# A change to a kernel

A Trainium2 kernel in Tile for eight cores. Each change is traced through the code before it is run; then its result is given, and at the end why.

## The reference

~~~python
import numpy as np
import jax
import jax.numpy as jnp
def _softmax(x, axis=-1):
    return jax.nn.softmax(x, axis=axis)
def _gelu(x):
    return jax.nn.gelu(x, approximate=True)
def _silu(x):
    return jax.nn.silu(x)
def _sigmoid(x):
    return jax.nn.sigmoid(x)
def _layernorm(x, axis=-1, eps=1e-5):
    m = jnp.mean(x, axis=axis, keepdims=True)
    v = jnp.var(x, axis=axis, keepdims=True)
    return (x - m) / jnp.sqrt(v + eps)
def _scatter_add(tgt, idx, src, axis=0):
    return tgt.at[idx].add(src)
def _segment_sum(src, seg, n):
    return jax.ops.segment_sum(src, seg, n)
kernel_name = 'mk_adj_preln_d2_adj_128_77babb'
def setup_float32(seed: int = 0):
    np.random.seed(seed)
    _w = jnp.asarray
    def _rec_inputs():
        import jax
        import jax.numpy as jnp
        _gk = jax.random.key(0)
        x = 7.22e-05 + 1 * jax.random.normal(jax.random.fold_in(_gk, 1), (8, 2048, 128), jnp.float32)
        _a = jax.random.bernoulli(jax.random.fold_in(_gk, 2), 0.0078125, (2048, 2048))
        _a = jnp.logical_or(_a, jnp.swapaxes(_a, -1, -2))
        _a = jnp.logical_or(_a, jnp.eye(2048, dtype=bool))
        _af = _a.astype(jnp.float32)
        _af = _af * jax.random.uniform(jax.random.fold_in(_gk, 3), (2048, 2048), jnp.float32, 0.05, 0.000976562)
        adj = _af
        return x, adj
    x, adj = _rec_inputs()
    def _L0_gnn_setup():
        import jax, jax.numpy as jnp
        import numpy as np
        B, N, F_IN, F_OUT, ORDERS = (32, 2048, 128, 128, 2)
        NUM_MATRICES = 2 * ORDERS + 1
        def _cheb_hops(x0, A, orders):
            hops = []
            x1 = jnp.einsum('bnf,nw->bwf', x0, A)
            hops.append(x1)
            xk_1, xk_2 = (x1, x0)
            for _ in range(2, orders + 1):
                x2 = 2.0 * jnp.einsum('bnf,nw->bwf', xk_1, A) - xk_2
                hops.append(x2)
                xk_1, xk_2 = (x2, xk_1)
            return hops
        key = jax.random.key(0)
        k1, k2, k3, k4, k5 = jax.random.split(key, 5)
        X = jax.random.normal(k1, (B, N, F_IN), dtype=jnp.float32)
        A1 = jax.random.uniform(k2, (N, N), dtype=jnp.float32) * (2.0 / N)
        A2 = jax.random.uniform(k3, (N, N), dtype=jnp.float32) * (2.0 / N)
        stdv = 1.0 / np.sqrt(F_OUT)
        Theta1 = jax.random.uniform(k4, (F_IN * NUM_MATRICES, F_OUT), dtype=jnp.float32, minval=-stdv, maxval=stdv)
        bias = jax.random.uniform(k5, (F_OUT,), dtype=jnp.float32, minval=-stdv, maxval=stdv)
        return {'X': X, 'A1': A1, 'A2': A2, 'Theta1': Theta1, 'bias': bias}
    _L0_gnn_all = _L0_gnn_setup()
    _L0_gnn_in = {k: v for k, v in _L0_gnn_all.items() if k in ('Theta1', 'bias', )}
    del _L0_gnn_all
    def _L1_gnn_setup():
        import jax, jax.numpy as jnp
        import numpy as np
        B, N, F_IN, F_OUT = (4, 4096, 128, 128)
        NEG_SLOPE = 0.2
        EDGE_PROB = 0.05
        key = jax.random.key(0)
        kx, ka, kw, ks, kd = jax.random.split(key, 5)
        x = jax.random.normal(kx, (B, N, F_IN), dtype=jnp.float32)
        a = (jax.random.uniform(ka, (N, N)) < EDGE_PROB).astype(jnp.float32)
        a = a.at[jnp.arange(N), jnp.arange(N)].set(1.0)
        bw = float(np.sqrt(6.0 / (F_IN + F_OUT)))
        w = jax.random.uniform(kw, (F_IN, F_OUT), minval=-bw, maxval=bw, dtype=jnp.float32)
        ba = float(np.sqrt(6.0 / (1 + F_OUT)))
        a_src = jax.random.uniform(ks, (F_OUT,), minval=-ba, maxval=ba, dtype=jnp.float32)
        a_dst = jax.random.uniform(kd, (F_OUT,), minval=-ba, maxval=ba, dtype=jnp.float32)
        return {'x': x, 'a': a, 'w': w, 'a_src': a_src, 'a_dst': a_dst}
    _L1_gnn_all = _L1_gnn_setup()
    _L1_gnn_in = {k: v for k, v in _L1_gnn_all.items() if k in ('w', 'a_src', 'a_dst', )}
    del _L1_gnn_all
    return {
        "x": x,
        "adj": adj,
        "L0_gnn_Theta1": _L0_gnn_in["Theta1"],
        "L0_gnn_bias": _L0_gnn_in["bias"],
        "L1_gnn_w": _L1_gnn_in["w"],
        "L1_gnn_a_src": _L1_gnn_in["a_src"],
        "L1_gnn_a_dst": _L1_gnn_in["a_dst"],
    }
def reference_float32(x, adj, L0_gnn_Theta1, L0_gnn_bias, L1_gnn_w, L1_gnn_a_src, L1_gnn_a_dst):
    import jax
    import jax.numpy as jnp
    def _L0_gnn_ref(X, A1, A2, Theta1, bias):
        import jax, jax.numpy as jnp
        import numpy as np
        B, N, F_IN, F_OUT, ORDERS = (32, 2048, 128, 128, 2)
        NUM_MATRICES = 2 * ORDERS + 1
        def _cheb_hops(x0, A, orders):
            hops = []
            x1 = jnp.einsum('bnf,nw->bwf', x0, A)
            hops.append(x1)
            xk_1, xk_2 = (x1, x0)
            for _ in range(2, orders + 1):
                x2 = 2.0 * jnp.einsum('bnf,nw->bwf', xk_1, A) - xk_2
                hops.append(x2)
                xk_1, xk_2 = (x2, xk_1)
            return hops
        xs = [X] + _cheb_hops(X, A1, ORDERS) + _cheb_hops(X, A2, ORDERS)
        x = jnp.stack(xs, axis=2)
        b, n = (X.shape[0], X.shape[1])
        x = x.reshape(b, n, -1)
        out = jax.nn.relu(x @ Theta1 + bias)
        return out
    def _L1_gnn_ref(x, a, w, a_src, a_dst):
        import jax, jax.numpy as jnp
        import numpy as np
        B, N, F_IN, F_OUT = (4, 4096, 128, 128)
        NEG_SLOPE = 0.2
        EDGE_PROB = 0.05
        h = jnp.einsum('bnf,fo->bno', x, w)
        e_src = jnp.einsum('bno,o->bn', h, a_src)
        e_dst = jnp.einsum('bno,o->bn', h, a_dst)
        e = jax.nn.leaky_relu(e_src[:, :, None] + e_dst[:, None, :], negative_slope=NEG_SLOPE)
        mask = (a > 0)[None, :, :]
        e = jnp.where(mask, e, -jnp.inf)
        alpha = jax.nn.softmax(e, axis=-1)
        out = jnp.einsum('bij,bjo->bio', alpha, h)
        return out
    h = jnp.maximum(_layernorm(x, axis=-1), 0.0)
    x = x + _L0_gnn_ref(h, adj, adj, L0_gnn_Theta1, L0_gnn_bias)
    h = jnp.maximum(_layernorm(x, axis=-1), 0.0)
    x = x + _L1_gnn_ref(h, adj, L1_gnn_w, L1_gnn_a_src, L1_gnn_a_dst)
    return x
_drawn_inputs = setup_float32
def setup_float32(seed=0):
    import zlib
    import numpy as np
    out = dict(_drawn_inputs(seed))
    spreads = {}
    factors = {}
    for name, (base, spread) in spreads.items():
        noise = np.random.default_rng([zlib.crc32(name.encode()), seed]).standard_normal(out[name].shape)
        drawn = base * np.exp(spread * noise) if base else spread * noise
        out[name] = jnp.asarray(drawn.astype(out[name].dtype))
    for name, factor in factors.items():
        out[name] = (out[name] * factor).astype(out[name].dtype)
    return out
def setup_inputs():
    return {k: jnp.asarray(v).astype(jnp.bfloat16) for k, v in setup_float32(0).items()}
def reference(**inputs):
    out = reference_float32(**{k: v.astype(jnp.float32) for k, v in inputs.items()})
    return jax.tree.map(lambda v: v.astype(jnp.bfloat16), out)
~~~

## The kernel

This version passes the check below.

~~~python
from concourse import mybir, bass, libnrt
A = mybir.AluOpType
AF = mybir.ActivationFunctionType
BF = mybir.dt.bfloat16
F32 = mybir.dt.float32
E = mybir.EngineType
BIG = -3e38
NEG = {(1, 0)}
NB = 16
EPS = 1e-5
SAFE = 13.0
def input_shard_spec():
    return {"x": (("core_a", "core_b", "hbm"), None, None)}
def route(arm, dst_rank):
    lg = arm.logical - arm.logical % 8 + dst_rank
    lg %= libnrt.TRN2_NUM_CORES_PER_NODE
    pd = libnrt.logical_to_physical_core_id(lg, arm.node_id_4, trn_type="TRN2")
    ps = arm.pa.phys
    pa = libnrt.PhysicalAddress.from_phys(pd)
    assert pd // 8 == ps // 8
    return pa, libnrt.get_dma_mask_from_physical(ps, pd)
def arrivals(arm, dst_rank):
    n = 0
    base = arm.logical - arm.logical % 8
    pd = libnrt.logical_to_physical_core_id((base + dst_rank) % 128, arm.node_id_4, trn_type="TRN2")
    for r in range(1, 8):
        ps = libnrt.logical_to_physical_core_id((base + r) % 128, arm.node_id_4, trn_type="TRN2")
        n += libnrt.get_dma_mask_from_physical(ps, pd).bit_count()
    return n
def kernel(tc, ins, outs):
    nc = tc.nc
    x, adj = ins["x"], ins["adj"]
    out = outs[0]
    pid = nc.partition_id()
    def rows(ap):
        return ap.rearrange("(c p t) f -> p c t f", c=4, t=4)
    evd = nc.dram_tensor("evd", [4, 8, 128, 512], BF)
    groups = [list(range(8))]
    with tc.sbuf_pool(name="sb", bufs=1) as sb, tc.sbuf_pool(name="wk", bufs=3) as wk, \
            tc.psum_pool(name="pp", bufs=2) as pp:
        xs = sb.tile([128, NB, 128], BF, name="xs")
        a2 = [sb.tile([128, 2, 2048], BF, name=f"a{k}") for k in range(NB // 2)]
        a = [a2[k // 2][:, k % 2, :] for k in range(NB)]
        th = sb.tile([128, 5, 128], BF, name="th")
        wext = sb.tile([128, 129], BF, name="wext")
        bias = sb.tile([128, 128], BF, name="bias")
        nc.vector.memset(bias[:], 0.0)
        zer = sb.tile([128, 512], BF, name="zer")
        nc.vector.memset(zer[:], 0.0)
        one0 = sb.tile([128, 128], BF, name="one0")
        nc.vector.memset(one0[:], 0.0)
        nc.vector.memset(one0[0:1, :], 1.0)
        asd = sb.tile([128, 2, 128], BF, name="asd")
        for c in range(4):
            nc.sync.dma_start(out=xs[:, 4 * c:4 * c + 4, :], in_=rows(x[0])[:, c])
        av = rows(adj)
        for k in range(NB):
            nc.sync.dma_start(out=a[k], in_=av[:, k // 4, k % 4])
            if k == 13:
                nc.sync.dma_start(out=th[:], in_=ins["L0_gnn_Theta1"].rearrange("(m f) o -> f m o", m=5))
        nc.sync.dma_start(out=wext[:, 0:128], in_=ins["L1_gnn_w"][:, :])
        nc.sync.dma_start(out=bias[0:1, :], in_=ins["L0_gnn_bias"].rearrange("(a f) -> a f", a=1))
        nc.sync.dma_start(out=asd[:, 0, :], in_=ins["L1_gnn_a_src"].rearrange("(a f) -> a f", a=1).to_broadcast([128, 128]))
        nc.sync.dma_start(out=asd[:, 1, :], in_=ins["L1_gnn_a_dst"].rearrange("(a f) -> a f", a=1).to_broadcast([128, 128]))
        own = sb.tile([128, 2048], BF, name="own")
        nc.sync.dma_start(out=own[:], in_=adj.rearrange("(s t) w -> s t w", t=4)[bass.ds((pid // 4 + 2) * 128, 128), bass.ds(pid % 4, 1), :]
                          .rearrange("s a w -> s (a w)"))
        idn = sb.tile([128, 128], BF, name="idn")
        nc.gpsimd.memset(idn[:], 0.0)
        nc.gpsimd.affine_select(out=idn[:], in_=idn[:], pattern=[[-1, 128]], compare_op=A.not_equal,
                                fill=1.0, base=0, channel_multiplier=1)
        mone = sb.tile([128, 1], F32, name="mone")
        nc.gpsimd.memset(mone[:], -1.0)
        epst = sb.tile([128, 1], F32, name="epst")
        nc.gpsimd.memset(epst[:], EPS)
        def layernorm(src, dst, nd):
            n = src.shape[1]
            st = wk.tile([128, 4, 6], F32, name="st")
            mv = wk.tile([128, 4, 2], F32, name="mv")
            for t in range(n):
                nc.vector.bn_stats(st[:, t, :], src[:, t, :])
                nc.vector.bn_aggr(mv[:, t, :], st[:, t, :])
            rs = wk.tile([128, 4], F32, name="rs")
            nc.scalar.activation(rs[:, 0:n], mv[:, 0:n, 1], AF.Ln, bias=epst[:])
            nc.scalar.activation(rs[:, 0:n], rs[:, 0:n], AF.Exp, scale=-0.5)
            if nd < n:
                nm = wk.tile([128, 4], F32, name="nm")
                nc.vector.scalar_tensor_tensor(nm[:, nd:n], mv[:, nd:n, 0], -1.0, rs[:, nd:n], A.mult, A.mult)
            if nd:
                tmp = wk.tile([128, 4, 128], BF, name="lnt", bufs=2)
                for t in range(nd):
                    nc.vector.tensor_scalar(tmp[:, t, :], src[:, t, :], mv[:, t, 0:1], rs[:, t:t + 1], A.subtract, A.mult)
                nc.vector.tensor_scalar(dst[:, 0:nd, :], tmp[:, 0:nd, :], 0.0, None, A.max)
            for t in range(nd, n):
                nc.scalar.activation(dst[:, t, :], src[:, t, :], AF.Relu, bias=nm[:, t:t + 1], scale=rs[:, t:t + 1])
        nc.scalar.preload_act_table_set("natural_log_exp_and_others")
        h0 = [sb.tile([128, 4, 128], BF, name=f"h0_{c}") for c in range(4)]
        h0T = [sb.tile([128, 8, 128], BF, name=f"h0T_{c}") for c in range(2)]
        with tc.manual_schedule(engines={mybir.EngineType.Activation}):
            for c in range(4):
                layernorm(xs[:, 4 * c:4 * c + 4, :], h0[c][:], 4 if c == 0 else 2)
        t24 = wk.tile([128, 128], F32, name="t24", bufs=1)
        nc.vector.tensor_tensor(t24[:], th[:, 2, :], th[:, 4, :], A.add)
        thA = sb.tile([128, 128], BF, name="thA")
        nc.vector.tensor_tensor(thA[:], th[:, 0, :], t24[:], A.subtract)
        thB = sb.tile([128, 128], BF, name="thB")
        nc.vector.tensor_tensor(thB[:], th[:, 1, :], th[:, 3, :], A.add)
        thC = sb.tile([128, 128], BF, name="thC")
        nc.vector.tensor_scalar(thC[:], t24[:], 2.0, None, A.mult)
        mA = [[sb.tile([128, 4, 512], BF, name=f"mA{jc}{ic}") for ic in range(2)] for jc in range(4)]
        mB = [sb.tile([128, 8, 512], BF, name=f"mB{jc}") for jc in range(4)]
        wv = [a[k].rearrange("p (c q t) -> p c t q", c=4, t=4) for k in range(NB)]
        wo = own[:].rearrange("p (c q t) -> p c t q", c=4, t=4)
        p1T = [sb.tile([128, 512], BF, name=f"p1T{c}") for c in range(4)]
        p1v = [p1T[c][:].rearrange("p (q t) -> p t q", t=4) for c in range(4)]
        with tc.psum_pool(name="p1", bufs=1) as p1:
            acc = [p1.tile([128, 512], F32, name=f"acc{q}") for q in range(4)]
            for w in range(10):
                nc.tensor.matmul(acc[w % 4][:], lhsT=zer[:, 0:128], rhs=zer[:], start=True, stop=True)
            for k in range(NB):
                for q in range(4):
                    nc.tensor.matmul(acc[q][:], lhsT=h0[k // 4][:, k % 4, :], rhs=a[k][:, 512 * q:512 * q + 512],
                                     start=(k == 0), stop=(k == NB - 1))
                if k < 8 and k % 2 == 1:
                    for jc in range(4):
                        pt = pp.tile([128, 4, 256], BF, name="pt")
                        for t in range(4):
                            for kk in range(2):
                                nc.tensor.transpose(pt[:, t, 128 * kk:128 * kk + 128], wv[k - 1 + kk][:, jc, t, :], idn[:])
                        i0 = 128 * ((k - 1) % 4)
                        neg = (jc, k // 4) in NEG
                        nc.vector.tensor_scalar(mA[jc][k // 4][:, :, i0:i0 + 256], pt[:], 0.0, BIG if neg else None,
                                                A.is_le if neg else A.is_gt, *([A.mult] if neg else []))
                if k in (9, 11):
                    h = (k - 9) // 2
                    pt = pp.tile([128, 8, 128], BF, name="pt")
                    for j in range(8):
                        nc.tensor.transpose(pt[:, j, :], h0[2 * h + j // 4][:, j % 4, :], idn[:])
                    nc.scalar.copy(h0T[h][:], pt[:])
            ms = tc.manual_schedule(engines={E.PE, E.DVE, E.Activation, E.Pool})
            ms.__enter__()
            evac = [nc.vector.tensor_copy, nc.scalar.copy]
            Z = h0
            pz = [None] * 4
            def zB(c):
                pz[c] = pp.tile([128, 4, 128], F32, name="pz") if c < 2 else p1.tile([128, 4, 128], F32, name=f"pz{c}", tag=f"acc{c - 2}")
                for t in range(4):
                    nc.tensor.matmul(pz[c][:, t, :], lhsT=h0T[c // 2][:, 4 * (c % 2) + t, :], rhs=thB[:], start=(t == 0), stop=False,
                                     skip_group_check=True)
            def zC(c):
                for t in range(4):
                    nc.tensor.matmul(pz[c][:, t, :], lhsT=p1v[c][:, t, :], rhs=thC[:], start=False, stop=True,
                                     skip_group_check=True)
                evac[c % 2](Z[c][:], pz[c][:])
            own_t = []
            def own_half(h):
                pt = pp.tile([128, 8, 128], BF, name="pt")
                for j in range(8):
                    nc.tensor.transpose(pt[:, j, :], wo[:, 2 * h + j // 4, j % 4, :], idn[:])
                own_t.append(pt)
            for q in range(4):
                evac[q % 2](p1T[q][:], acc[q][:])
            zB(0)
            zB(1)
            own_half(0)
            zC(0)
            zC(1)
            zB(2)
            zB(3)
            zC(2)
            zC(3)
        cc_cm = tc.collective(replica_groups=groups, shared_outs=[m[:] for m in mB] + [evd[:, :, :, :]], sems=8)
        cc = cc_cm.__enter__()
        mo = [sb.tile([128, 512], BF, name=f"mo{jc}") for jc in range(4)]
        def bcast(jc):
            nc.vector.tensor_scalar(mo[jc][:].rearrange("p (a b) -> p a b", a=4), own_t[jc // 2][:, 4 * (jc % 2):4 * (jc % 2) + 4, :], 0.0, None, A.is_gt)
            cc.remote_dma_broadcast_einops(mB[jc][:], mo[jc][:], remote_sem=cc.sems[jc], repeat="R p f -> S p R f")
        bcast(0)
        bcast(1)
        wa = sb.tile([128, 2], F32, name="wa")
        for q in range(2):
            tmp = wk.tile([128, 128], F32, name="wtmp", bufs=1)
            nc.vector.tensor_tensor(tmp[:], wext[:, 0:128], asd[:, q, :], A.mult)
            nc.vector.reduce_sum(wa[:, q:q + 1], tmp[:], axis=mybir.AxisListType.X)
        wsb = sb.tile([128, 128], BF, name="wsb")
        nc.vector.memset(wsb[:], 1.0)
        wsq = sb.tile([128, 4], BF, name="wsq")
        nc.vector.tensor_tensor(wsq[:, 0:2], wa[:], wa[:], A.mult)
        safe = sb.tile([128, 1], F32, name="safe")
        unsafe = sb.tile([128, 1], mybir.dt.int32, name="unsafe")
        flag = []
        def guard():
            pf = pp.tile([128, 2], F32, name="pf", tag="pt")
            nc.tensor.matmul(pf[:], lhsT=wsb[:], rhs=wsq[:, 0:2], start=True, stop=True)
            nc.vector.reduce_sum(safe[:], pf[:], axis=mybir.AxisListType.X)
            nc.vector.tensor_scalar(safe[:], safe[:], SAFE, None, A.is_le)
            nc.vector.tensor_scalar(unsafe[:], safe[:], -1.0, 1.0, A.mult, A.add)
            nc.vector.tensor_scalar(wa[:], wa[:], safe[:], None, A.mult)
            nc.vector.tensor_scalar(wext[:, 0:128], wext[:, 0:128], safe[:], None, A.mult)
            nc.vector.tensor_copy(wext[:, 128:129], wa[:, 1:2])
            nc.vector.tensor_scalar(wsb[:], wsb[:], wa[:, 0:1], None, A.mult)
            flag.append(nc.values_load(unsafe[0:1, 0:1], min_val=0, max_val=1))
        x1all = sb.tile([128, NB, 128], F32, name="x1")
        x1 = [x1all[:, 4 * c:4 * c + 4, :] for c in range(4)]
        hh = [sb.tile([128, 4, 129], BF, name=f"hh{c}") for c in range(4)]
        dq = [sb.tile([128, 4], F32, name=f"dq{c}") for c in range(4)]
        dv = [sb.tile([128, 4], F32, name=f"dv{c}") for c in range(4)]
        r = own[:].rearrange("p (a b) -> p a b", a=4)
        h2T = [p1T[c][:].rearrange("p (a b) -> p a b", a=4) for c in range(4)]
        pzs, lns, sd = {}, {}, {}
        def hop2(g, lo, hi):
            c, h = g // 2, g % 2
            if lo == 0:
                pzs[g] = pp.tile([128, 2, 128], F32, name="pz")
            for m in range(lo, hi):
                t, k = 2 * h + m // 18, m % 18
                o = pzs[g][:, m // 18, :]
                if k < NB:
                    nc.tensor.matmul(o, lhsT=wv[k][:, c, t, :], rhs=Z[k // 4][:, k % 4, :], start=(k == 0), stop=False)
                elif k == NB:
                    nc.tensor.matmul(o, lhsT=h0T[c // 2][:, 4 * (c % 2) + t, :], rhs=thA[:], start=False, stop=False)
                else:
                    nc.tensor.matmul(o, lhsT=one0[:], rhs=bias[:], start=False, stop=True)
        def xv(g):
            return x1[g // 2][:, 2 * (g % 2):2 * (g % 2) + 2, :]
        def post1(g):
            nc.vector.scalar_tensor_tensor(xv(g), pzs[g][:], 0.0, xs[:, 2 * g:2 * g + 2, :], A.max, A.add)
            st = wk.tile([128, 4, 6], F32, name="st")
            mv = wk.tile([128, 4, 2], F32, name="mv")
            for t in range(2):
                nc.vector.bn_stats(st[:, t, :], xv(g)[:, t, :])
            for t in range(2):
                nc.vector.bn_aggr(mv[:, t, :], st[:, t, :])
            rs = wk.tile([128, 4], F32, name="rs")
            lns[g] = mv, rs
        def post1b(g):
            mv, rs = lns[g]
            nc.scalar.activation(rs[:, 0:2], mv[:, 0:2, 1], AF.Ln, bias=epst[:])
            nc.scalar.activation(rs[:, 0:2], rs[:, 0:2], AF.Exp, scale=-0.5)
        def post2(g):
            mv, rs = lns[g]
            nm = wk.tile([128, 4], F32, name="nm")
            nc.vector.scalar_tensor_tensor(nm[:, 0:2], mv[:, 0:2, 0], -1.0, rs[:, 0:2], A.mult, A.mult)
            h2 = wk.tile([128, 2, 128], BF, name="h2", bufs=3)
            for t in range(2):
                nc.scalar.activation(h2[:, t, :], xv(g)[:, t, :], AF.Relu, bias=nm[:, t:t + 1], scale=rs[:, t:t + 1])
            lns[g] = h2
        def post3(g):
            c, h = g // 2, g % 2
            pt = pp.tile([128, 2, 128], BF, name="pt")
            for t in range(2):
                nc.tensor.transpose(pt[:, t, :], lns[g][:, t, :], idn[:])
            nc.scalar.copy(h2T[c][:, 2 * h:2 * h + 2, :], pt[:])
        def post4(g):
            c, h = g // 2, g % 2
            b = slice(2 * h, 2 * h + 2)
            ps = pp.tile([128, 258], F32, name="ps", tag="pt")
            for t in range(2):
                nc.tensor.matmul(ps[:, 256 + t:257 + t], lhsT=h2T[c][:, 2 * h + t, :], rhs=wext[:, 128:129], start=True, stop=True)
            nc.tensor.matmul(ps[:, 0:256], lhsT=wsb[:], rhs=h2T[c][:, b, :].rearrange("p a b -> p (a b)"), start=True, stop=True)
            ph = pp.tile([128, 2, 128], F32, name="ph", tag="pt")
            for t in range(2):
                nc.tensor.matmul(ph[:, t, :], lhsT=h2T[c][:, 2 * h + t, :], rhs=wext[:, 0:128], start=True, stop=True)
            nc.scalar.activation(dq[c][:, b], ps[:, 256:258], AF.Exp, scale=0.8)
            nc.scalar.activation(r[:, c, 256 * h:256 * h + 256], ps[:, 0:256], AF.Exp, scale=0.8)
            nc.scalar.activation(dv[c][:, b], ps[:, 256:258], AF.Exp, scale=0.2)
            sd[g] = ph
        def post5(g, act=False):
            c, h = g // 2, g % 2
            for t in range(2):
                o, v = hh[c][:, 2 * h + t, 0:128], dv[c][:, 2 * h + t:2 * h + t + 1]
                if act or t == 1:
                    nc.scalar.activation(o, sd[g][:, t, :], AF.Copy, scale=v)
                else:
                    nc.vector.tensor_scalar(o, sd[g][:, t, :], v, None, A.mult)
            nc.scalar.copy(hh[c][:, 2 * h:2 * h + 2, 128], dv[c][:, 2 * h:2 * h + 2])
        spare = []
        def mask(jc, j0, j1, ic):
            if ic < 2:
                return mA[jc][ic][:, j0:j1, :]
            return mB[jc][:, 4 * (ic - 2):4 * (ic - 2) + 4, 128 * j0:128 * j1].rearrange("p i (j b) -> p i j b", j=j1 - j0)
        def ts(jc, j0, j1, ics, b0=None, b1=None, h=None):
            nj, ni = j1 - j0, len(ics)
            if h is None:
                if spare:
                    tt = spare.pop().rearrange("p a b -> p (a b)")
                elif ni == 2:
                    tt = wk.tile([128, 4096], BF, name="tw", bufs=1)[:]
                else:
                    tt = wk.tile([128, 2048], BF, name="tt", bufs=4)[:]
                tt = tt[:, 0:nj * ni * 512]
                if ics[0] < 2:
                    tt = tt.rearrange("p (j n w) -> p j n w", j=nj, n=ni)
                else:
                    tt = tt.rearrange("p (i j b) -> p i j b", i=4 * ni, j=nj)
                h = {"tt": tt}
                for n, ic in enumerate(ics):
                    h[ic] = mask(jc, j0, j1, ic), tt[:, :, n, :] if ics[0] < 2 else tt[:, 4 * n:4 * n + 4]
            tt = h["tt"]
            rr = r[:, ics[0]:ics[-1] + 1, :].rearrange("p a b -> p (a b)")
            if ics[0] >= 2:
                rr = rr.rearrange("p (i b) -> p i b", b=128)
            for t in range(j0 if b0 is None else b0, j1 if b1 is None else b1):
                o = tt[:, t - j0].rearrange("p n w -> p (n w)") if ics[0] < 2 else tt[:, :, t - j0, :]
                nc.vector.tensor_scalar(o, rr, dq[jc][:, t:t + 1], 1.0, A.mult, A.max)
            return h
        zed = {}
        def zs(jc, ics, b0=0, b1=4, h=None):
            h = ts(jc, 0, 4, ics, 0, 0) if h is None else h
            for t in range(b0, b1):
                nc.scalar.activation(h["tt"][:, :, t, :], r[:, ics[0]:ics[-1] + 1, :].rearrange("p a (i b) -> p (a i) b", b=128),
                                     AF.Relu, scale=dq[jc][:, t:t + 1], bias=mone[:])
            for ic in ics:
                zed[jc, ic] = h[ic][1]
            return h
        def tm(h, ic, eng=None, b=None, z=False):
            m, w = h[ic]
            if b is not None:
                m, w = (m[:, b], w[:, b]) if ic < 2 else (m[:, :, b], w[:, :, b])
            (eng or nc.vector).tensor_tensor(w if z else m, m, w, A.mult)
        def acc_mask(h, ic):
            m, w = h[ic]
            nc.gpsimd.dma_start(out=w, in_=m, accum_op=A.add)
        def relu(h, ic, act=True):
            m, w = h[ic]
            if act:
                nc.scalar.activation(m, w, AF.Relu)
            else:
                nc.vector.tensor_scalar(m, w, 0.0, None, A.max)
        def P(jc, jb, ic, ib):
            if ic < 2:
                return mA[jc][ic][:, jb, 128 * ib:128 * ib + 128]
            return mB[jc][:, 4 * (ic - 2) + ib, 128 * jb:128 * jb + 128]
        pg = {}
        done = {}
        def gat(ic, jcs, p2):
            if ic not in pg:
                pool, tag = [(p2, "pg0"), (p2, "pg1"), (pp, "pz"), (pp, "pt")][ic]
                pg[ic] = [pool.tile([128, 2, 129], F32, name=f"pg{ic}_{h}", tag=tag) for h in range(2)]
                done[ic] = 0
            for jc in jcs:
                jc, z = jc if isinstance(jc, tuple) else (jc, False)
                done[ic] += 1
                for jb in range(4):
                    for t in range(4):
                        nc.tensor.matmul(pg[ic][t // 2][:, t % 2, :], lhsT=zed[jc, ic][:, t, jb, :] if z else P(jc, jb, ic, t),
                                         rhs=hh[jc][:, jb, :],
                                         start=(done[ic] == 1 and jb == 0 and t % 2 == 0),
                                         stop=(done[ic] == (4 if ic < 2 else 6) and jb == 3), skip_group_check=True)
        res = {}
        tmps = {}
        def fin1(ic):
            tmps[ic] = wk.tile([128, 4, 128], F32, name="fint", bufs=1)
            rc = wk.tile([128, 4], F32, name="rc")
            for h in range(2):
                nc.vector.reciprocal(rc[:, 2 * h:2 * h + 2], pg[ic][h][:, :, 128])
                for t in range(2):
                    b = 2 * h + t
                    nc.scalar.activation(tmps[ic][:, b, :], pg[ic][h][:, t, 0:128], AF.Copy, scale=rc[:, b:b + 1])
        def fin2(ic):
            res[ic] = wk.tile([128, 4, 128], BF, name="res", bufs=4)
            nc.vector.tensor_tensor(res[ic][:], tmps[ic][:], x1[ic][:], A.add)
        def fin(ic):
            res[ic] = wk.tile([128, 4, 128], BF, name="res", bufs=4)
            rc = wk.tile([128, 4], F32, name="rc")
            for h in range(2):
                nc.vector.reciprocal(rc[:, 2 * h:2 * h + 2], pg[ic][h][:, :, 128])
                for t in range(2):
                    b = 2 * h + t
                    nc.vector.scalar_tensor_tensor(res[ic][:, b, :], pg[ic][h][:, t, 0:128], rc[:, b:b + 1],
                                                   x1[ic][:, b, :], A.mult, A.add)
        def slow():
            wide = [a2[k][:].rearrange("p a b -> p (a b)") for k in range(NB // 2)]
            d, e, ng = [wide[k].bitcast(F32) for k in range(3)]
            hs = wide[3][:, 0:2048].rearrange("p (k f) -> p k f", f=128)
            ar = wide[3][:, 2048:4096]
            pe = wide[4][:, 0:2048]
            pT = wide[4][:, 2048:4096].rearrange("p (k f) -> p k f", f=128)
            w0 = wide[5][:, 0:128]
            wr = wide[5][:, 128:256]
            ones = wide[5][:, 256:384]
            ws = wide[5][:, 384:385]
            aa = wide[6][:, 0:256].rearrange("p (q f) -> p q f", q=2)
            v2 = wide[7].bitcast(F32)
            tmp, wv2, sc, mx = v2[:, 0:128], v2[:, 128:130], v2[:, 130:130 + NB], v2[:, 150:152]
            nc.sync.dma_start(out=w0, in_=ins["L1_gnn_w"][:, :])
            for q, n in enumerate(["L1_gnn_a_src", "L1_gnn_a_dst"]):
                nc.sync.dma_start(out=aa[:, q, :], in_=ins[n].rearrange("(a f) -> a f", a=1).to_broadcast([128, 128]))
                nc.vector.tensor_tensor(tmp, w0, aa[:, q, :], A.mult)
                nc.vector.reduce_sum(wv2[:, q:q + 1], tmp, axis=mybir.AxisListType.X)
            nc.vector.tensor_copy(ws, wv2[:, 0:1])
            nc.vector.memset(ones, 1.0)
            nc.vector.tensor_scalar(wr, ones, wv2[:, 1:2], None, A.mult)
            for c in range(4):
                p = pp.tile([128, 4, 128], F32, name="pd", tag="pt")
                nc.tensor.matmul(p[:].rearrange("p a b -> p (a b)"), lhsT=wr, rhs=h2T[c][:, :, :].rearrange("p a b -> p (a b)"), start=True, stop=True)
                nc.vector.tensor_copy(d.rearrange("p (c q t) -> p c t q", c=4, t=4)[:, c], p[:])
                p = pp.tile([128, 4, 128], F32, name="pd", tag="pt")
                for t in range(4):
                    nc.tensor.matmul(p[:, t, :], lhsT=h2T[c][:, t, :], rhs=w0, start=True, stop=True)
                nc.vector.tensor_copy(hs[:, 4 * c:4 * c + 4, :], p[:])
            pv = pe.rearrange("p (c q t) -> p c t q", c=4, t=4)
            p = pp.tile([128, NB], F32, name="pc", tag="pt")
            for k in range(NB):
                nc.tensor.matmul(p[:, k:k + 1], lhsT=h2T[k // 4][:, k % 4, :], rhs=ws, start=(k == 0), stop=True, skip_group_check=True)
            nc.vector.tensor_copy(sc[:, 0:NB], p[:])
            with tc.For_i(0, NB) as k:
                nc.sync.dma_start(out=ar, in_=adj.rearrange("(s t) w -> s t w", t=4)[bass.ds((k // 4) * 128, 128), bass.ds(k % 4, 1), :]
                                  .rearrange("s a w -> s (a w)"))
                nc.vector.tensor_scalar(e, d, sc[:, bass.ds(k, 1)], None, A.add)
                nc.vector.scalar_tensor_tensor(e, e, 0.2, e, A.mult, A.max)
                nc.vector.tensor_scalar(ng, ar, 0.0, -1e38, A.is_le, A.mult)
                nc.vector.tensor_tensor(e, e, ng, A.add)
                nc.vector.reduce_max(mx[:, 0:1], e, axis=mybir.AxisListType.X)
                nc.vector.tensor_scalar(mx[:, 0:1], mx[:, 0:1], -1.0, None, A.mult)
                nc.scalar.activation(pe, e, AF.Exp, bias=mx[:, 0:1])
                nc.vector.reduce_sum(mx[:, 1:2], pe, axis=mybir.AxisListType.X)
                nc.vector.reciprocal(mx[:, 1:2], mx[:, 1:2])
                for b in range(2):
                    p = pp.tile([128, 8, 128], BF, name="pq", tag="pt")
                    for j in range(8):
                        nc.tensor.transpose(p[:, j, :], pv[:, 2 * b + j // 4, j % 4, :], idn[:])
                    nc.vector.tensor_copy(pT[:, 8 * b:8 * b + 8, :], p[:])
                p = pp.tile([128, 128], F32, name="po", tag="pt")
                for j in range(NB):
                    nc.tensor.matmul(p[:], lhsT=pT[:, j, :], rhs=hs[:, j, :], start=(j == 0), stop=(j == NB - 1))
                xk = x1all[:, bass.ds(k, 1), :].rearrange("p a f -> p (a f)")
                nc.vector.scalar_tensor_tensor(xk, p[:], mx[:, 1:2], xk, A.mult, A.add)
        ov = out[:, :, :].rearrange("r (c p t) f -> c r p (t f)", c=4, t=4)
        def send(ic):
            src = res[ic][:].rearrange("p a b -> p (a b)")
            for arm in tc.SwitchCoreId([E.Pool], n=256):
                if arm.logical % 8:
                    pa, mask_ = route(arm, 0)
                    cc.remote_dma(evd[ic, arm.logical % 8], src, remote_sem=cc.sems[4 + ic], pid=pa.pnc, routing_id=pa.rid,
                                  dma_engine_mask=mask_)
                else:
                    cc.wait_inc(cc.sems[4 + ic], arrivals(arm, 0), acquire=[evd[ic, 1:8]])
            nc.sync.dma_start(out=ov[ic][0], in_=src, cond=pid == 0)
            nc.sync.dma_start(out=ov[ic][1:8], in_=evd[ic, 1:8], cond=pid == 0)
        with tc.psum_pool(name="p2", bufs=2) as p2:
            PL = nc.gpsimd
            hop2(0, 0, 18)
            own_half(1)
            bcast(2)
            bcast(3)
            hop2(0, 18, 30)
            guard()
            hop2(0, 30, 36)
            H = {}
            def tsq(key, jc, ics, j0, j1):
                for t in range(j0, j1):
                    def f(t=t):
                        H[key] = ts(jc, 0, 4, ics, t, t + 1, H.get(key))
                    yield f
            queue = [(.26, 1, f) for f in tsq("00", 0, [0], 0, 4)]
            queue += [(0, 1, lambda: tm(H["00"], 0, PL))]
            queue += [(.26, 2, f) for f in tsq("10", 1, [0], 0, 2)]
            queue += [(.26, 3, f) for f in tsq("11", 1, [1], 0, 4)]
            queue += [(0, 3, lambda: tm(H["11"], 1, PL))]
            queue += [(.26, 3, f) for f in tsq("10", 1, [0], 2, 4)]
            queue += [(0, 3, lambda: acc_mask(H["10"], 0))]
            queue += [(.26, 3, f) for f in tsq("01", 0, [1], 0, 4)]
            queue += [(0, 3, lambda: tm(H["01"], 1, PL))]
            queue += [(.4, 4, f) for f in tsq("2", 2, [0, 1], 0, 2)]
            queue += [(.6, 4, lambda: relu(H["10"], 0, False))]
            def work(budget, half):
                while queue and queue[0][1] <= half and budget >= queue[0][0] - .05:
                    c, _, f = queue.pop(0)
                    f()
                    budget -= c
            for g in range(7):
                post1(g)
                if g > 0:
                    work(.53, g - 2)
                    hop2(g + 1, 0, 10)
                    post3(g - 1)
                    post1b(g)
                    hop2(g + 1, 10, 20)
                    post4(g - 1)
                    post2(g)
                    work(.27, g - 2)
                    post5(g - 1)
                    hop2(g + 1, 20, 36)
                    if g < 6:
                        work(.53, g - 1)
                else:
                    post1b(g)
                    post2(g)
                    hop2(g + 1, 0, 36)
            post1(7)
            for jc in range(4):
                cc.wait_inc(cc.sems[jc], 16, acquire=[mB[jc][:]])
            post3(6)
            post1b(7)
            gat(0, [0], p2)
            post4(6)
            work(.4, 5)
            post2(7)
            spare.extend(a2[k][:] for k in range(NB // 2))
            gat(1, [1], p2)
            post3(7)
            gat(2, [0], p2)
            post4(7)
            post5(6, True)
            post5(7, True)
            work(9, 5)
            with tc.If(flag[0], preferred_fallthrough_block=True):
                slow()
            ts(2, 0, 4, [0, 1], 2, 4, H["2"])
            tm(H["2"], 1, PL)
            tm(H["2"], 0)
            gat(0, [1], p2)
            gat(1, [0], p2)
            gat(0, [2], p2)
            gat(2, [2], p2)
            T3 = ts(3, 0, 4, [0, 1])
            T0 = zs(0, [2, 3])
            tm(T3, 0)
            gat(0, [3], p2)
            tm(T3, 1)
            tm(T0, 2, PL, slice(0, 2), z=True)
            tm(T0, 2, PL, slice(2, 4), z=True)
            fin1(0)
            T1 = ts(1, 0, 4, [2, 3])
            gat(3, [0], p2)
            gat(1, [2, 3], p2)
            fin2(0)
            send(0)
            tm(T0, 3, PL, slice(0, 2), z=True)
            tm(T1, 2)
            T2 = zs(2, [2, 3], 0, 2)
            fin1(1)
            tm(T1, 3)
            gat(3, [2], p2)
            fin2(1)
            send(1)
            tm(T0, 3, PL, slice(2, 4), z=True)
            zs(2, [2, 3], 2, 4, T2)
            gat(2, [1, (0, True)], p2)
            gat(3, [1], p2)
            T4 = ts(3, 0, 4, [2, 3])
            tm(T4, 2)
            gat(2, [3], p2)
            gat(3, [(0, True)], p2)
            tm(T4, 3)
            gat(3, [3], p2)
            tm(T2, 2, z=True)
            gat(2, [(2, True)], p2)
            tm(T2, 3, z=True)
            gat(3, [(2, True)], p2)
            fin1(2)
            fin2(2)
            send(2)
            fin(3)
            send(3)
        ms.__exit__(None, None, None)
        cc_cm.__exit__(None, None, None)
~~~

## The check

Each version is built for the chip and then run in the instruction-level simulator with its race detector on. The run must end, and the outputs must be finite and agree with the reference within bounds. A version can fail by a data race, a semaphore race, a deadlock, NaN or inf, wrong values, a read of memory that it has not written, or a refusal by the build. The simulator fills memory that was never written with NaN and refuses most reads of bytes that still belong to an earlier tile. Tile gives a tile its slot at its first write; tiles of one tag take their slots in the order in which the code first writes them, while other ready work may be reordered; a deadlock over slots is found when the kernel is built.

## Change 1, to the kernel above

~~~diff
--- before.py
+++ after.py
@@ -169,7 +169,7 @@
             zB(3)
             zC(2)
             zC(3)
-        cc_cm = tc.collective(replica_groups=groups, shared_outs=[m[:] for m in mB] + [evd[:, :, :, :]], sems=8)
+        cc_cm = tc.collective(replica_groups=groups, shared_outs=[m[:] for m in mB] + [evd[:, :, :, :]], sems=9)
         cc = cc_cm.__enter__()
         mo = [sb.tile([128, 512], BF, name=f"mo{jc}") for jc in range(4)]
         def bcast(jc):
@@ -313,10 +313,12 @@
             for ic in ics:
                 zed[jc, ic] = h[ic][1]
             return h
-        def tm(h, ic, eng=None, b=None, z=False):
+        def tm(h, ic, eng=None, b=None, z=False, i=slice(0, 4)):
             m, w = h[ic]
             if b is not None:
                 m, w = (m[:, b], w[:, b]) if ic < 2 else (m[:, :, b], w[:, :, b])
+            if ic >= 2:
+                m, w = m[:, i], w[:, i]
             (eng or nc.vector).tensor_tensor(w if z else m, m, w, A.mult)
         def acc_mask(h, ic):
             m, w = h[ic]
@@ -333,20 +335,22 @@
             return mB[jc][:, 4 * (ic - 2) + ib, 128 * jb:128 * jb + 128]
         pg = {}
         done = {}
-        def gat(ic, jcs, p2):
+        def gat(ic, jcs, p2, half=(0, 1)):
             if ic not in pg:
                 pool, tag = [(p2, "pg0"), (p2, "pg1"), (pp, "pz"), (pp, "pt")][ic]
                 pg[ic] = [pool.tile([128, 2, 129], F32, name=f"pg{ic}_{h}", tag=tag) for h in range(2)]
-                done[ic] = 0
+                done[ic] = [0, 0]
             for jc in jcs:
                 jc, z = jc if isinstance(jc, tuple) else (jc, False)
-                done[ic] += 1
+                for h in half:
+                    done[ic][h] += 1
                 for jb in range(4):
                     for t in range(4):
-                        nc.tensor.matmul(pg[ic][t // 2][:, t % 2, :], lhsT=zed[jc, ic][:, t, jb, :] if z else P(jc, jb, ic, t),
-                                         rhs=hh[jc][:, jb, :],
-                                         start=(done[ic] == 1 and jb == 0 and t % 2 == 0),
-                                         stop=(done[ic] == (4 if ic < 2 else 6) and jb == 3), skip_group_check=True)
+                        if t // 2 in half:
+                            n = done[ic][t // 2]
+                            nc.tensor.matmul(pg[ic][t // 2][:, t % 2, :], lhsT=zed[jc, ic][:, t, jb, :] if z else P(jc, jb, ic, t),
+                                             rhs=hh[jc][:, jb, :], start=(n == 1 and jb == 0 and t % 2 == 0),
+                                             stop=(n == (4 if ic < 2 else 6) and jb == 3), skip_group_check=True)
         res = {}
         tmps = {}
         def fin1(ic):
@@ -357,18 +361,6 @@
                 for t in range(2):
                     b = 2 * h + t
                     nc.scalar.activation(tmps[ic][:, b, :], pg[ic][h][:, t, 0:128], AF.Copy, scale=rc[:, b:b + 1])
-        def fin2(ic):
-            res[ic] = wk.tile([128, 4, 128], BF, name="res", bufs=4)
-            nc.vector.tensor_tensor(res[ic][:], tmps[ic][:], x1[ic][:], A.add)
-        def fin(ic):
-            res[ic] = wk.tile([128, 4, 128], BF, name="res", bufs=4)
-            rc = wk.tile([128, 4], F32, name="rc")
-            for h in range(2):
-                nc.vector.reciprocal(rc[:, 2 * h:2 * h + 2], pg[ic][h][:, :, 128])
-                for t in range(2):
-                    b = 2 * h + t
-                    nc.vector.scalar_tensor_tensor(res[ic][:, b, :], pg[ic][h][:, t, 0:128], rc[:, b:b + 1],
-                                                   x1[ic][:, b, :], A.mult, A.add)
         def slow():
             wide = [a2[k][:].rearrange("p a b -> p (a b)") for k in range(NB // 2)]
             d, e, ng = [wide[k].bitcast(F32) for k in range(3)]
@@ -426,18 +418,32 @@
                     nc.tensor.matmul(p[:], lhsT=pT[:, j, :], rhs=hs[:, j, :], start=(j == 0), stop=(j == NB - 1))
                 xk = x1all[:, bass.ds(k, 1), :].rearrange("p a f -> p (a f)")
                 nc.vector.scalar_tensor_tensor(xk, p[:], mx[:, 1:2], xk, A.mult, A.add)
+        def fin2(ic, eng=None):
+            res[ic] = wk.tile([128, 4, 128], BF, name="res", bufs=4)
+            (eng or nc.vector).tensor_tensor(res[ic][:], tmps[ic][:], x1[ic][:], A.add)
+        def fin(ic, h):
+            if ic not in res:
+                res[ic] = wk.tile([128, 4, 128], BF, name="res", bufs=4)
+            rc = wk.tile([128, 4], F32, name="rc")
+            nc.vector.reciprocal(rc[:, 0:2], pg[ic][h][:, :, 128])
+            for t in range(2):
+                b = 2 * h + t
+                nc.vector.scalar_tensor_tensor(res[ic][:, b, :], pg[ic][h][:, t, 0:128], rc[:, t:t + 1],
+                                               x1[ic][:, b, :], A.mult, A.add)
         ov = out[:, :, :].rearrange("r (c p t) f -> c r p (t f)", c=4, t=4)
-        def send(ic):
-            src = res[ic][:].rearrange("p a b -> p (a b)")
+        def send(ic, lo=0, hi=4, sem=None):
+            sem = cc.sems[4 + ic if sem is None else sem]
+            lo, hi = 128 * lo, 128 * hi
+            src = res[ic][:].rearrange("p a b -> p (a b)")[:, lo:hi]
             for arm in tc.SwitchCoreId([E.Pool], n=256):
                 if arm.logical % 8:
                     pa, mask_ = route(arm, 0)
-                    cc.remote_dma(evd[ic, arm.logical % 8], src, remote_sem=cc.sems[4 + ic], pid=pa.pnc, routing_id=pa.rid,
+                    cc.remote_dma(evd[ic, arm.logical % 8, :, lo:hi], src, remote_sem=sem, pid=pa.pnc, routing_id=pa.rid,
                                   dma_engine_mask=mask_)
                 else:
-                    cc.wait_inc(cc.sems[4 + ic], arrivals(arm, 0), acquire=[evd[ic, 1:8]])
-            nc.sync.dma_start(out=ov[ic][0], in_=src, cond=pid == 0)
-            nc.sync.dma_start(out=ov[ic][1:8], in_=evd[ic, 1:8], cond=pid == 0)
+                    cc.wait_inc(sem, arrivals(arm, 0), acquire=[evd[ic, 1:8, :, lo:hi]])
+            nc.sync.dma_start(out=ov[ic][0][:, lo:hi], in_=src, cond=pid == 0)
+            nc.sync.dma_start(out=ov[ic][1:8, :, lo:hi], in_=evd[ic, 1:8, :, lo:hi], cond=pid == 0)
         with tc.psum_pool(name="p2", bufs=2) as p2:
             PL = nc.gpsimd
             hop2(0, 0, 18)
@@ -527,32 +533,35 @@
             gat(1, [2, 3], p2)
             fin2(0)
             send(0)
-            tm(T0, 3, PL, slice(0, 2), z=True)
             tm(T1, 2)
             T2 = zs(2, [2, 3], 0, 2)
             fin1(1)
-            tm(T1, 3)
+            zs(2, [2, 3], 2, 4, T2)
             gat(3, [2], p2)
+            T4 = ts(3, 0, 4, [2, 3])
             fin2(1)
             send(1)
+            tm(T0, 3, PL, slice(0, 2), z=True)
             tm(T0, 3, PL, slice(2, 4), z=True)
-            zs(2, [2, 3], 2, 4, T2)
             gat(2, [1, (0, True)], p2)
-            gat(3, [1], p2)
-            T4 = ts(3, 0, 4, [2, 3])
             tm(T4, 2)
             gat(2, [3], p2)
-            gat(3, [(0, True)], p2)
+            tm(T2, 2, z=True)
+            gat(2, [(2, True)], p2)
+            tm(T1, 3)
+            fin1(2)
+            gat(3, [1, (0, True)], p2)
+            fin2(2, PL)
+            send(2)
             tm(T4, 3)
             gat(3, [3], p2)
-            tm(T2, 2, z=True)
-            gat(2, [(2, True)], p2)
-            tm(T2, 3, z=True)
-            gat(3, [(2, True)], p2)
-            fin1(2)
-            fin2(2)
-            send(2)
-            fin(3)
-            send(3)
+            tm(T2, 3, i=slice(0, 2), z=True)
+            gat(3, [(2, True)], p2, (0,))
+            tm(T2, 3, i=slice(2, 4), z=True)
+            gat(3, [(2, True)], p2, (1,))
+            fin(3, 0)
+            send(3, 0, 2)
+            fin(3, 1)
+            send(3, 2, 4, 8)
         ms.__exit__(None, None, None)
         cc_cm.__exit__(None, None, None)
~~~

### Trace

1. The diff, hunk by hunk:
 - `sems=8` becomes `sems=9`.
 - `tm` gains `i`, applied on dimension 1 when `ic >= 2`.
 - `gat` gains `half`, and `done[ic]` becomes one count per half; it touches the banks of `pg[ic][0]` and `pg[ic][1]`.
 - The old `fin2` and `fin` go. The new `fin2` takes an engine and the new `fin(ic, h)` does one half; tags `res` (4 slots) and `rc` (3 slots).
 - `send` gains `lo`, `hi`, `sem`, with slices of `res`, `evd` and `ov`.
 - The tail is reordered. Pool does `fin2(2, PL)`, and block 3 is finished and sent in two halves.

2. `tm` shapes. `mask` for `ic >= 2` gives `[128, 4 i, 4 j, 128]`. `tt` is `"p (i j b) -> p i j b"` with i = 8, and `tt[:, 4*n:4*n+4]` has the same shape. `m[:, i]` with `slice(0, 2)` takes row blocks 0 and 1. `gat` reads `zed[jc, ic][:, t, jb, :]`, so t = 0, 1 are exactly those blocks. With `b` given, `m[:, :, b]` keeps four dimensions and the default `i` keeps all of dimension 1. For `ic < 2` the new slice is skipped. The earlier calls keep their meaning.

3. Accumulation counts. For ic = 0 the calls are `[0]`, `[1]`, `[2]`, `[3]`: both halves reach 4. For ic = 1: `[1]`, `[0]`, `[2, 3]`: 4. For ic = 2: `[0]`, `[2]`, `[1, (0, True)]`, `[3]`, `[(2, True)]`: 6. For ic = 3: `[0]`, `[2]`, `[1, (0, True)]`, `[3]` give 5 in each half, then `(2, True)` with half `(0,)` gives `[6, 5]` and with `(1,)` gives `[6, 6]`. `stop` falls at n = 6 and jb = 3 in each half. `start` falls at n = 1, jb = 0, t = 0 or 2, once per tile. The Trainium skill's PSUM page says a starting matmul clears the bits of its whole bank, so t = 1 and t = 3 then overwrite on first touch, as needed. No half gets a second start.

4. Does every `gat` in the new tail follow its masking?
 - `gat(2, [1, (0, True)])` needs `mB[1]` rows 0:4, written by `tm(T1, 2)`, and `zed[0, 2]`, written by the two Pool `tm(T0, 2, ...)`. Both come earlier.
 - `gat(2, [3])` follows `tm(T4, 2)`.
 - `gat(2, [(2, True)])` follows `tm(T2, 2, z=True)`, itself after both `zs` halves.
 - `gat(3, [1, (0, True)])` follows `tm(T1, 3)` and both Pool `tm(T0, 3, ...)`.
 - `gat(3, [3])` follows `tm(T4, 3)`.
 - Half 0 of `(2, True)` follows i = 0:2, and half 1 follows i = 2:4.
 - The raw reads `gat(3, [0])` and `gat(3, [2])` use `mB[0]` and `mB[2]`, which are never overwritten, because `z=True` writes `w`.
 No block is read unmasked by mistake, and none is left out.

5. Is a buffer still live when it is taken again? `spare` begins with eight tiles. T3, T0, T1, T2 and T4 pop one each, in the same order as before; even if key "2" took one, six is enough. T1 now lives longer, but nothing else pops its tile. `fint` has one slot: `fin2(0)` precedes `fin1(1)` and `fin2(1)` precedes `fin1(2)`. `rc` is first written by `fin1(0)`, `fin1(1)`, `fin1(2)`, `fin(3, 0)`, `fin(3, 1)`; the fourth waits for readers of the first, which stand far above it. `res` is allocated four times, since `if ic not in res` keeps block 3 in one tile. Each slot wait points backwards in program order, so no cycle forms.

6. PSUM banks at the end. `fin(3, 0)` reads `pg[3][0]` on the Vector engine while the tensor engine may write `pg[3][1]`. These are two tiles of tag `pt`, each 2*129*4 = 1032 bytes, padded to a bank of its own. Every write of half 0 precedes `fin(3, 0)` in the code. `fin1(2)` reads `pg[2]` in the `pz` banks while `gat(3, ...)` writes `pt` banks. The collision question closes on separate banks.

7. `fin2(2, PL)` on GpSimd: inputs `tmps[2]` and `x1[2]` are F32 in SBUF, output `res[2]` is BF in SBUF. The Trainium skill's PSUM page bars GpSimd from PSUM, and no operand is there. The next Pool work, `send(2)`, starts a remote DMA from that tile. Could the DMA read before the add has landed? The tile is traced as written by the add and read through `src`, so a wait on the add's completion is generated for the transfer; Pool queue order is not what orders it.

8. `send` indices. For the full range lo, hi = 0, 512 and every slice equals the old operand. For block 3, ranges 0:256 and 256:512 split `(t f)` after t = 1. `evd[3, r, :, 0:256]` and its source are both `[128, 256]`; `ov[3][1:8, :, 0:256]` and `evd[3, 1:8, :, 0:256]` are both `[7, 128, 256]`. Rows of 512 bytes lie inside the tensor, and together the halves cover it all.

9. Semaphores. `4 + ic if sem is None else sem` parses as `(4 + ic)` or `sem`. Blocks 0 to 3 use 4 to 7, and the second half of block 3 uses 8, the last of nine; `bcast` uses 0 to 3. So each `wait_inc(sem, arrivals(arm, 0), ...)` sees one transfer from each of seven senders, with the same masks and 128 partitions as before. Two halves sharing one semaphore would have been ambiguous; they do not.

10. Does `fin(3, 1)` collide with the transfer of the first half? It writes bytes 512:1024 of each partition of `res[3]`, while the DMA reads bytes 0:512. On core 0, late arrivals land in columns 256:512 while the sync DMA reads 0:256. Byte ranges are disjoint; a coarser tracker would only add a wait, and that wait cannot depend on core 0 from the senders' side.

11. Deadlock across cores: only core 0 waits in `send`. It has already made its own broadcasts, and senders wait on nothing later from it. Pool on core 0 stalls in `send(1)` before `tm(T0, 3, ...)`, which delays only core 0. The moved Pool work is not needed by any other core.

12. Weighing: no fault has been followed to a failure. The riskiest new access is the split exchange of block 3, closed by the separate semaphore `send(3, 2, 4, 8)` and the disjoint `lo:hi` columns. Next is the Pool-written `res[2]` sent from Pool, closed by the tracked write. Forecast: the run should end with correct values.

Verdict before the run: it passes the check (chance of passing: 86 in 100).

### Result

The version passed the check.

## Why change 1 passed

A near version gave wrong values:

~~~text
AssertionError: relative error 2.101343e-02 > 2e-2
assert 0.02101342641188158 < 0.02
~~~

From that version to this one:

~~~diff
--- before.py
+++ after.py
@@ -314,8 +314,10 @@
                 zed[jc, ic] = h[ic][1]
             return h
-        def tm(h, ic, eng=None, b=None, z=False):
+        def tm(h, ic, eng=None, b=None, z=False, i=slice(0, 4)):
             m, w = h[ic]
             if b is not None:
                 m, w = (m[:, b], w[:, b]) if ic < 2 else (m[:, :, b], w[:, :, b])
+            if ic >= 2:
+                m, w = m[:, i], w[:, i]
             (eng or nc.vector).tensor_tensor(w if z else m, m, w, A.mult)
         def acc_mask(h, ic):
@@ -554,7 +556,7 @@
             tm(T4, 3)
             gat(3, [3], p2)
-            tm(T2, 3, b=slice(0, 2), z=True)
+            tm(T2, 3, i=slice(0, 2), z=True)
             gat(3, [(2, True)], p2, (0,))
-            tm(T2, 3, b=slice(2, 4), z=True)
+            tm(T2, 3, i=slice(2, 4), z=True)
             gat(3, [(2, True)], p2, (1,))
             fin(3, 0)
~~~

The place most easily broken is the last masking of block 3. `gat(3, [(2, True)], p2, (0,))` runs t = 0 and 1 over all four `jb`, reading `zed[2, 3][:, t, jb, :]`: row blocks 0 and 1, every column block. The line just before it must have masked exactly that. `tm(T2, 3, i=slice(0, 2), z=True)` reaches `m, w = m[:, i], w[:, i]`, which cuts dimension 1, the row blocks, and keeps all of j. The second call masks rows 2 and 3 before half 1 reads them.

The near version masked with `b=slice(0, 2)`, which cuts dimension 2, the column blocks. Half 0 then read `jb` = 2 and 3 before `b=slice(2, 4)` masked them. Those were the unmasked results of `zs`: finite numbers, added for absent edges into both the sums and column 128, the normaliser. Only half 0 of block 3, through one `jc`, was touched, which fits an error of 2.101343e-02, just over 2e-2. No race arises, since read and later write stay in code order.

The rule comes from the code: the masked slice must cover what the next `gat` reads. The message gives only the error and names no pair; the two versions differ only in these `tm` lines.

The trace in hindsight. The forecast was right. Steps 2 and 4 decided it: dimension 1 holds the row blocks, and half 0 follows i = 0:2. Step 3's counts (4, 4, 6, 6) and step 6's 1032 bytes recount correctly.

Step 11 is false where it says "Pool on core 0 stalls in `send(1)`"; its "only core 0 waits in `send`" holds only of the sync DMA after the arms, not of Pool. `cc.wait_inc` by default executes nothing and holds no engine; the later accesses to its acquired `evd` slice wait, here the sync DMA that copies it to `ov`. Its finding that the cores do not deadlock stands.

The pass settles, for the simulator, the doubts about the Pool-written `res[2]` and the split exchange; a chip was not run.

To carry over. When a masking step is split so that a consumer can start on half of it, check that the split runs along the axis by which the consumer's half selects its data, and that every index the consumer loops over is already masked.
